# A change to a kernel

A Trainium2 kernel in Tile. Each change is traced through the code before it is run; then its result is given, and at the end why.

## The inputs

The reference program's inputs, by name, type and shape:

~~~text
L0_attn_x: float32 [1, 1024, 512]
L0_attn_Wq: float32 [4096, 512]
L0_attn_Wk: float32 [1024, 512]
L0_attn_Wv: float32 [1024, 512]
L0_attn_Wo: float32 [512, 4096]
L0_attn_q_norm_w: float32 [128]
L0_attn_k_norm_w: float32 [128]
L0_ffn_gate_w: int32 [512, 1792]
L0_ffn_gate_z: int32 [4, 1792]
L0_ffn_gate_s: float32 [4, 1792]
L0_ffn_up_w: int32 [512, 1792]
L0_ffn_up_z: int32 [4, 1792]
L0_ffn_up_s: float32 [4, 1792]
L0_ffn_down_w: int32 [1792, 512]
L0_ffn_down_z: int32 [14, 512]
L0_ffn_down_s: float32 [14, 512]
~~~

## The kernel

This version passes the check below.

~~~python
import math
from contextlib import ExitStack
import numpy as np
import concourse.bass as bass
import concourse.tile as tile
from concourse import mybir
from concourse.masks import make_identity
from concourse._compat import with_exitstack
F32 = mybir.dt.float32
F32R = mybir.dt.float32r
F16 = mybir.dt.float16
BF16 = mybir.dt.bfloat16
I32 = mybir.dt.int32
AF = mybir.ActivationFunctionType
ALU = mybir.AluOpType
AX = mybir.AxisListType
PSUM = bass.MemoryType.PSUM
DRAM = bass.MemoryType.DRAM
P = 128
S = 1024
DM = 512
H = 32
HKV = 8
NH = 4
HD = 128
FF = 1792
NI = FF // P
NT = S // P
HT = NT // 2
KT = DM // P
WARM = 40
QB = 256
NQT = QB // P
MAGIC = 0x5F3759DF
Q_SCALE = 2.0**11
P_SCALE = 2.0**14
V_SCALE = 2.0**14
X_SCALE = 2.0**4
W_SCALE = 2.0**14
FIRST_ORDER = ((3,), (2,), (1,), (0,))
ORDER = ((2,), (3,), (0,), (1,))
LAST_ORDER = ((2,), (3,), (1,), (0,))
AV_LAG = 9
KEYS_STEP = 4
VALUES_STEP = 24
LAST_ROOTS = {1: 24, 0: 36}
LAST_PAIRS = {4: 46, 5: 78, 6: 110, 7: 142, 2: 174, 3: 221, 0: 224, 1: 229}
LAST_QUERIES = {4: 217, 5: 219, 6: 225, 7: 227, 2: 233, 3: 235, 0: 241, 1: 243}
WO_SPLIT = 6
WO_SCALE = 8
WO_LOAD = 10
GATE_LOADS = [211, 219, 235, 251]
GATE_SUMS = [227, 235, 251, 259]
PF_BUFS = 5
P16_BUFS = 5
OH_BUFS = 8
_START = 2 ** (-(2 ** (-(math.log2(H) - 3))))
SLOPES = np.array([_START * _START**i for i in range(H)], dtype=np.float32)
STEEPER = [float(SLOPES[i]) / float(SLOPES[NH - 1]) for i in range(NH)]
@with_exitstack
def attention_gated_by_ffn_kernel(ctx, tc, x, gu_w, gu_z, gu_s, dn_w, dn_z, dn_s, wq, wkv, wo, qnw, knw, out):
    nc = tc.nc
    ve, se, ge, te, sp = nc.vector, nc.scalar, nc.gpsimd, nc.tensor, nc.sync
    const = ctx.enter_context(tc.tile_pool(name="const", bufs=1))
    dram = ctx.enter_context(tc.tile_pool(name="scratch", bufs=1, space=DRAM))
    psum = []
    def ps2(name):
        return psum[0].tile([P, 2, 512], F32, tag="s", name=name)
    def ps1(tag, name):
        return psum[0].tile([P, 512], F32, tag=tag, name=name)
    def rsqrt_seed(v, y):
        ve.tensor_scalar(y.bitcast(I32), v.bitcast(I32), 1, None, ALU.logical_shift_right)
        ve.tensor_scalar(y.bitcast(I32), y.bitcast(I32), -1, MAGIC, ALU.mult, ALU.add)
    def rsqrt(pool, v, y, name, meanwhile):
        t = pool.tile([P, v.shape[1]], F32, name=f"{name}_t")
        se.activation(y, v, AF.Sqrt)
        meanwhile()
        ve.reciprocal(y, y)
        ve.scalar_tensor_tensor(t, v, -0.5, y, ALU.mult, ALU.mult)
        ve.tensor_tensor(t, t, y, ALU.mult)
        ve.scalar_tensor_tensor(y, t, 1.5, y, ALU.add, ALU.mult)
    def split_r(src, hi, lo, meanwhile=lambda: None):
        se.copy(hi, src)
        meanwhile()
        ve.tensor_tensor(lo, src, hi.bitcast(F32) if hi.dtype == F32R else hi, ALU.subtract)
    def mm3(ps, lhs, rhs, first, last):
        (lh, ll), (rh, rl) = lhs, rhs
        te.matmul(ps, lhsT=lh, rhs=rh, start=first, stop=False)
        te.matmul(ps, lhsT=lh, rhs=rl, start=False, stop=False)
        te.matmul(ps, lhsT=ll, rhs=rh, start=False, stop=last)
    ident = const.tile([P, P], F32, name="ident")
    make_identity(nc, ident)
    ones_bf = const.tile([P, P], BF16, name="ones_bf")
    ve.memset(ones_bf, 1.0)
    rv = const.tile([P, HKV], F32, name="rv")
    swo = const.tile([P, HKV], F32, name="swo")
    swo16 = const.tile([P, HKV], BF16, name="swo16")
    sg = const.tile([P, HKV], F32, name="sg")
    isg = const.tile([P, HKV], F32, name="isg")
    rvs = const.tile([P, HKV], F32, name="rvs")
    wn = const.tile([P, HD], F32, name="wn")
    cs = const.tile([P, NH], F32, name="cs")
    rc = const.tile([P, 1], F32, name="rc")
    eps = const.tile([P, 3 * HKV // 2, NH], F32, name="eps")
    steep = const.tile([P, NH], F32, name="steep")
    for i in range(NH):
        ve.memset(steep[:, i : i + 1], (STEEPER[i] / Q_SCALE) ** 2)
    gsT = const.tile([P, NI, 2, KT], F32, name="gsT")
    kd = [dram.tile([P, 2, NT, 2 * HD], F16, name=f"kd{i}") for i in range(HKV // 2)]
    vd = [dram.tile([P, NT, 2 * HD], F16, name=f"vd{g}") for g in range(HKV)]
    qd = [dram.tile([NT, P, 2 * NH * HD], F16, name=f"qd{g}") for g in range(HKV)]
    ald = [dram.tile([1, 2 * HD], F32, name=f"ald{i}") for i in range(HKV // 2)]
    gd = dram.tile([NT, P, DM], F32, name="gd")
    left = ExitStack()
    xp = left.enter_context(tc.tile_pool(name="xnT", bufs=1))
    xth = xp.tile([P, KT, S], F16, name="xth")
    xtl = xp.tile([P, KT, S], F16, name="xtl")
    wp = left.enter_context(tc.tile_pool(name="w", bufs=1))
    wide = ctx.enter_context(tc.tile_pool(name="wide", bufs=2, side="right"))
    ffn = ExitStack()
    fp = ffn.enter_context(tc.tile_pool(name="ffn", bufs=1, side="right"))
    h = fp.tile([P, NI, S], F32, name="h")
    gp = ffn.enter_context(tc.tile_pool(name="gu", bufs=2, side="right"))
    fpsum = ffn.enter_context(tc.tile_pool(name="ffn_psum", bufs=4, space=PSUM))
    def pair(name):
        return fpsum.tile([P, 2, 512], F32, tag="pair", name=name)
    gu_raw, gu_int = {}, {}
    z16 = gp.tile([NI, KT * 256], F16, name="z16", bufs=1)
    pick = gp.tile([NI, NI, P], F16, name="pick", bufs=1)
    def gu_zeros():
        zt = gp.tile([NI, KT, 256], I32, tag="wi", name="zt", bufs=3)
        sp.dma_start(zt, gu_z.rearrange("k n c -> n k c"))
        se.copy(pick, ident[:NI, :NI].unsqueeze(2).to_broadcast([NI, NI, P]))
        se.copy(z16, zt.rearrange("n k c -> n (k c)"))
    def gu_load(it):
        wi = gp.tile([P, KT, 256], I32, tag="wi", name=f"gui{it}", bufs=3)
        if it:
            sp.dma_start(wi, gu_w[it])
        else:
            for m in range(2):
                sp.dma_start(wi[:, :, m * P : m * P + P], gu_w[it][:, :, m * P : m * P + P])
        gu_raw[it] = wi
    def gu_spread(it):
        ps = pair(f"z_ps{it}")
        for k in range(2):
            te.matmul(ps[:, k, :], lhsT=pick[:, it, :], rhs=z16[:, k * 512 : k * 512 + 512], start=True, stop=True)
        gu_raw[it, "z"] = ps.rearrange("p a c -> p (a c)").rearrange("p (k c) -> p k c", k=KT)
    def gu_subtract(it, m=None):
        if it not in gu_int:
            gu_int[it] = gp.tile([P, KT, 256], F16, tag="wq", name=f"guq{it}", bufs=3)
        c = slice(0, 256) if m is None else slice(m * P, m * P + P)
        ve.tensor_tensor(gu_int[it][:, :, c], gu_raw[it][:, :, c], gu_raw[it, "z"][:, :, c], ALU.subtract)
    gu_sums, behind = {}, ([], [])
    def gu_scaled(unit, m, j, ps):
        it, tb = unit
        w = ps.shape[1]
        if j == 0:
            if tb is None or m == 0:
                tag = m if tb is None else (it + tb + 1) % 2
                two = gu_sums[unit, "tile"] = gp.tile([P, 2, S], F32, tag=("gs", "us")[tag], name=f"g{m}_{it}_{tb}")
            else:
                two = gu_sums[unit, "tile"][:, :, 512:]
            for i in range(2):
                gu_sums[unit, m, 2 * i] = two[:, i, :w]
        a = gu_sums[unit, m, j - j % 2]
        scale = gsT[:, it, m, j : j + 1]
        if j % 2 == 0:
            se.activation(a, ps, AF.Copy, scale=scale)
        else:
            ve.scalar_tensor_tensor(a, ps, scale, a, ALU.mult, ALU.add)
    def gu_first(m, banks):
        two = gp.tile([P, 2, S], F32, tag=("gs", "us")[m], name=f"g{m}_first")
        parts = [two[:, 0, :512], two[:, 1, :512], two[:, 0, 512:]]
        for j, a in enumerate(parts):
            se.activation(a, banks[j], AF.Copy, scale=gsT[:, 0, m, j : j + 1])
        gu_sums[(0, 0), m, 0] = parts[0]
        def rest():
            a, b, c = parts
            ve.scalar_tensor_tensor(c, banks[3], gsT[:, 0, m, 3:4], c, ALU.mult, ALU.add)
            ge.tensor_tensor(a, a, b, ALU.add)
            ge.tensor_tensor(a, a, c, ALU.add)
        return rest
    def gu_total(unit, m):
        a = gu_sums[unit, m, 0]
        ge.tensor_tensor(a, a, gu_sums.pop((unit, m, 2)), ALU.add)
    def gu_gate(unit):
        a = gu_sums[unit, 0, 0]
        se.activation(a, a, AF.Silu)
    def gu_h(unit):
        it, tb = unit
        cols = slice(0, S) if tb is None else slice(tb * 512, tb * 512 + 512)
        engine = ge if tb is None and it % 2 else ve
        engine.tensor_tensor(h[:, it, cols], gu_sums.pop((unit, 0, 0)), gu_sums.pop((unit, 1, 0)), ALU.mult)
    def gu_finish(k):
        if behind[k]:
            (gu_gate, gu_h)[k](behind[k].pop(0))
    def gu_unit(it, tb, subtract=None, first=False, halfway=lambda: None, finish=True, meanwhile=lambda: None, total=True):
        unit = (it, tb)
        w = gu_int[it]
        rest = []
        if subtract is not None and tb is not None:
            gu_spread(subtract)
        for m in range(2):
            ws = slice(m * P, m * P + P)
            banks = {}
            for j in range(KT):
                if tb is None:
                    banks[j] = pair(f"gu_ps{it}_{m}_{j}")
                    for x in (xth, xtl):
                        for k in range(2):
                            te.matmul(
                                banks[j][:, k, :], lhsT=w[:, j, ws], rhs=x[:, j, k * 512 : k * 512 + 512], start=x is xth, stop=x is xtl
                            )
                    banks[j] = banks[j].rearrange("p a c -> p (a c)")
                else:
                    if j % 2 == 0:
                        both = pair(f"gu_ps{it}_{tb}_{m}_{j}")
                    banks[j] = both[:, j % 2, :]
                    if not (first and m == 0):
                        for x in (xth, xtl):
                            te.matmul(
                                banks[j], lhsT=w[:, j, ws], rhs=x[:, j, tb * 512 : tb * 512 + 512], start=x is xth, stop=x is xtl
                            )
                    elif j == KT - 1:
                        for c in (0, 256):
                            for x in (xth, xtl):
                                for i in range(KT):
                                    te.matmul(
                                        banks[i][:, c : c + 256], lhsT=w[:, i, ws], rhs=x[:, i, c : c + 256], start=x is xth, stop=x is xtl
                                    )
                if tb is None:
                    gu_scaled(unit, m, j, banks[j])
                elif j % 2 and not first:
                    for i in (j - 1, j):
                        gu_scaled(unit, m, i, banks[i])
                if j == 0 and finish and tb is None:
                    gu_finish(m)
                    if total and m == 1:
                        gu_total(unit, 0)
                if m == 0 and j == (1 if tb is not None else 0) and subtract is not None:
                    if tb is None:
                        gu_spread(subtract)
                    gu_subtract(subtract)
                    if subtract + 3 < NI:
                        gu_load(subtract + 3)
                if m == 0 and j == 1 and tb is None:
                    meanwhile()
            if first:
                rest.append(gu_first(m, banks))
            elif total and not (tb is None and m == 0):
                gu_total(unit, m)
            for _ in range(finish if tb is not None else 0):
                gu_finish(m)
            if m == 0:
                halfway()
        for k in range(2):
            behind[k].append(unit)
        return rest
    mv = [const.tile([P, HT, 2], F32, name=f"mv{i}") for i in range(2)]
    rstd, xs, xn, xt_ps, st = {}, {}, {}, {}, {}
    def ln_load(t):
        if t < HT:
            xs[t] = gp.tile([P, DM], F32, tag="dsi" if t % 2 else "dzi", name=f"xs{t}")
        else:
            k = t - HT
            xs[t] = h[:, NI - 2 + k // 2, (k % 2) * DM : (k % 2 + 1) * DM]
        sp.dma_start(xs[t], x[t * P : (t + 1) * P, :])
    def ln_stats(t):
        st[t] = const.tile([P, 6], F32, tag="st", name=f"st{t}", bufs=3)
        ve.bn_stats(st[t], xs[t])
    def ln_moments(t):
        ve.bn_aggr(mv[t // HT][:, t % HT, :], st.pop(t))
    def ln_rstd(half, meanwhile=lambda: None):
        var = const.tile([P, HT], F32, name=f"var{half}")
        ve.tensor_scalar(var, mv[half][:, :, 1], 1e-5, 1.0 / X_SCALE**2, ALU.add, ALU.mult)
        rstd[half] = const.tile([P, HT], F32, name=f"rstd{half}")
        rsqrt(const, var, rstd[half], f"ln{half}", meanwhile)
    def ln_norm(t):
        half, r = divmod(t, HT)
        xn[t] = gp.tile([P, DM], F32, tag="hl" if t % 2 else "hh", name=f"xn{t}", bufs=3)
        if t in (HT, HT + 1):
            if t == HT:
                shift = const.tile([P, HT], F32, name="shift")
                ve.scalar_tensor_tensor(shift, mv[half][:, :, 0], -1.0, rstd[half], ALU.mult, ALU.mult)
                xn["shift"] = shift
            se.activation(xn[t], xs[t], AF.Identity, bias=xn["shift"][:, r : r + 1], scale=rstd[half][:, r : r + 1])
            return
        ve.tensor_scalar(xn[t], xs[t], mv[half][:, r, 0:1], rstd[half][:, r : r + 1], ALU.subtract, ALU.mult)
    def ln_transpose(t):
        xt_ps[t] = pair(f"xt_ps{t}")[:, 0, :].rearrange("p (j c) -> p j c", j=KT)
        for j in range(KT):
            te.transpose(xt_ps[t][:, j, :], xn[t][:, j * P : j * P + P], ident)
    def ln_split(t):
        cols = slice(t * P, (t + 1) * P)
        split_r(xt_ps[t], xth[:, :, cols], xtl[:, :, cols])
    sp.dma_start(gsT, gu_s.rearrange("p n m k -> p (n m k)"))
    ve.tensor_scalar(gsT, gsT, 1.0 / X_SCALE, None, ALU.mult)
    for t in range(HT):
        ln_load(t)
        if t == 1:
            gu_zeros()
    gu_load(0)
    for t in range(HT, NT):
        ln_load(t)
    gu_load(1)
    gu_load(2)
    warm = pair("warm")[:, 0, :]
    for i in range(WARM):
        te.transpose(warm[:, :P], ident, ident)
    gu_spread(0)
    for t in range(HT):
        ln_stats(t)
        if t:
            ln_moments(t - 1)
    ln_moments(HT - 1)
    ln_rstd(0, lambda: gu_subtract(0, 0))
    for t in range(HT):
        ln_norm(t)
        ln_transpose(t)
    gu_subtract(0, 1)
    for t in range(HT):
        ln_split(t)
    for it in (1, 2):
        gu_spread(it)
        gu_subtract(it)
    for it in (3, 4, 5):
        gu_load(it)
    rest = gu_unit(0, 0, first=True, finish=False)
    for t in range(HT, NT):
        ln_stats(t)
        if t > HT:
            ln_moments(t - 1)
    ln_moments(NT - 1)
    ln_rstd(1)
    for t in range(HT, NT):
        ln_norm(t)
    for f in rest:
        f()
    gu_unit(1, 0, finish=False)
    for t in range(HT, NT):
        ln_transpose(t)
        ln_split(t)
    gu_unit(2, 0, finish=2)
    gu_unit(0, 1, finish=1)
    gu_unit(1, 1, finish=1)
    gu_unit(2, 1, 3, finish=1)
    dn_raw, dn_w_hl, dn_h_hl = {}, {}, {}
    def dn_load(it):
        if it % 2 == 0:
            wi = gp.tile([P, 2, DM], I32, tag="wi", name=f"dni{it}", bufs=3)
            sp.dma_start(wi, dn_w[it * P : (it + 2) * P, :].rearrange("(t p) c -> p t c", p=P))
            dn_raw["pair"] = (wi, wi.bitcast(F32))
        zi = gp.tile([P, DM], I32, tag="dzi", name=f"dnz{it}")
        si = gp.tile([P, DM], F32, tag="dsi", name=f"dns{it}")
        sp.dma_start(zi, dn_z[it].partition_broadcast(P))
        sp.dma_start(si, dn_s[it].partition_broadcast(P))
        dn_raw[it] = tuple(w[:, it % 2, :] for w in dn_raw["pair"]) + (zi, si)
    def dn_dequant(it, engine=ge):
        wi, wf, zi, si = dn_raw[it]
        ve.tensor_tensor(wf, wi, zi, ALU.subtract)
        engine.tensor_tensor(wf, wf, si, ALU.mult)
    def dn_split_w(it):
        if it % 2 == 0:
            wh = gp.tile([P, 2, DM], F32R, tag="wq", name=f"dnh{it}", bufs=3)
            wl = gp.tile([P, 2, DM], F32R, tag="dwl", name=f"dnl{it}")
            dn_w_hl["pair"] = (wh, wl)
        dn_w_hl[it] = tuple(w[:, it % 2, :] for w in dn_w_hl["pair"])
        split_r(dn_raw.pop(it)[1], *dn_w_hl[it])
    def dn_split_h(it, tb):
        hh = gp.tile([P, 512], F32R, tag="hh", name=f"hh{it}_{tb}", bufs=3)
        hl = gp.tile([P, 512], F32R, tag="hl", name=f"hl{it}_{tb}", bufs=3)
        split_r(h[:, it, tb * 512 : tb * 512 + 512], hh, hl)
        dn_h_hl[it, tb] = (hh, hl)
    wo_raw = {}
    def wo_squares_load(g):
        wo_raw[g] = gp.tile([P, NH, DM], F32, tag=("gs", "us")[g % 2], name=f"wo_sq{g}")
        sp.dma_start(wo_raw[g], wo[g * NH * HD : (g + 1) * NH * HD, :].rearrange("(i p) c -> p i c", p=P))
    def wo_squares(g):
        w = wo_raw.pop(g).rearrange("p i c -> p (i c)")
        se.activation(w, w, AF.Square, accum_out=swo[:, g : g + 1])
    qwb = wp.tile([P, HD], F32, name="qwb")
    kwb = wp.tile([P, HD], F32, name="kwb")
    wm = wp.tile([P, 1], F32, name="wm")
    def norm_weights():
        sp.dma_start(qwb, qnw.partition_broadcast(P))
        sp.dma_start(kwb, knw.partition_broadcast(P))
        ve.tensor_tensor(wn, qwb, kwb, ALU.mult)
        ve.tensor_reduce(wm, wn, AX.X, ALU.max, apply_absolute_value=True)
        ve.tensor_scalar(wm, wm, 1e-5, None, ALU.max)
        for i in range(NH):
            ve.tensor_scalar(cs[:, i : i + 1], wm, STEEPER[i] / (Q_SCALE * Q_SCALE * math.sqrt(HD)), None, ALU.mult)
        ve.reciprocal(rc, cs[:, NH - 1 : NH])
        ve.reciprocal(wm, wm)
        ve.tensor_scalar(wn, wn, wm, -Q_SCALE, ALU.mult, ALU.mult)
    clock, finishing = [0], {}
    def finish_step():
        for f in finishing.pop(clock[0], ()):
            f()
        clock[0] += 1
    def defer(steps, f):
        finishing.setdefault(clock[0] + steps, []).append(f)
    def spare(k, name):
        return (ps2 if k else pair)(name)[:, 0, :]
    class Projection:
        def __init__(self, k, kind, i):
            self.k, self.kind, self.i, self.name = k, kind, i, f"{kind}{i}"
            self.n = NH if kind == "q" else 2
            self.f, self.ss, self.inv = {}, {}, {}
            self.by_root = k < 3 * HKV // 2 - 2
        def load(self, j):
            if j == 0:
                self.raw = wide.tile([P, KT, 512], F32, tag="wide", name=f"w{self.name}")
            sp.dma_start(self.raw[:, j], (wq if self.kind == "q" else wkv)[self.i, :, j])
        def squares(self, i):
            if i == 0:
                self.sa = wp.tile([P, NH], F32, tag="sa", name=f"sa_{self.name}")
                self.sb = wp.tile([P, NH], BF16, tag="sb", name=f"sb_{self.name}")
                self.sq = wp.tile([P, KT, 256], BF16, tag="sq", name=f"sq_{self.name}")
            if i < self.n:
                se.activation(
                    self.sq[:, :, :HD], self.raw[:, :, i * HD : (i + 1) * HD], AF.Square, accum_out=self.sa[:, i : i + 1]
                )
                return
            se.copy(self.sb[:, : self.n], self.sa[:, : self.n])
            if self.kind == "kv":
                se.activation(self.sq, self.raw[:, :, 256:512], AF.Square)
        def norms(self):
            n = self.n
            pn = spare(self.k, f"n2_ps{self.k}")
            te.matmul(pn[:, 256 : 256 + n], lhsT=ones_bf, rhs=self.sb[:, :n], start=True, stop=True)
            if self.kind == "kv":
                for j in range(KT):
                    te.matmul(pn[:, :256], lhsT=ones_bf, rhs=self.sq[:, j, :], start=j == 0, stop=j == KT - 1)
            wo = pn[:, 384 : 384 + HKV]
            if self.k == len(projections) - 1:
                te.matmul(wo, lhsT=ones_bf, rhs=swo16, start=True, stop=True)
            self.am = wp.tile([P, NH], F32, tag="am", name=f"am_{self.name}", bufs=2)[:, :n]
            ve.tensor_scalar(self.am, pn[:, 256 : 256 + n], 1.0 / W_SCALE**2, 1e-30, ALU.mult, ALU.max)
            rsqrt_seed(self.am, self.am)
            self.eps = eps[:, self.k, :n]
            ve.scalar_tensor_tensor(self.eps, self.am, 1e-6 * X_SCALE**2, self.am, ALU.mult, ALU.mult)
            if self.kind == "q":
                ve.tensor_tensor(self.eps, self.eps, steep, ALU.mult)
            if self.k == len(projections) - 1:
                wo_factors(wo)
            if self.kind == "kv":
                self.al = wp.tile([P, 256], F32, tag="al", name=f"al{self.i}")
                ve.tensor_scalar(self.al, pn[:, :256], DM * (X_SCALE / V_SCALE) ** 2, 1e-30, ALU.mult, ALU.max)
                rsqrt_seed(self.al, self.al)
        def scale(self):
            if self.kind == "kv":
                sp.dma_start(ald[self.i], self.al[0:1, :])
                wv = self.raw[:, :, 256:512]
                ve.tensor_tensor(wv, wv, self.al.unsqueeze(1).to_broadcast([P, KT, 256]), ALU.mult)
        def factors(self):
            if self.kind == "kv":
                self.ri = wp.tile([P, 2], F32, tag="ri", name=f"ri{self.i}")
                sp.dma_start(self.ri, ald[self.i].rearrange("o (i p) -> p (o i)", p=P))
        def undo(self):
            if self.kind == "kv":
                ve.reciprocal(self.ri, self.ri)
                ve.tensor_scalar(rv[:, 2 * self.i : 2 * self.i + 2], self.ri, 1.0 / X_SCALE, None, ALU.mult)
        def split_head(self, i):
            if i == 0:
                self.wh = wp.tile([P, KT, 512], F16, tag="wh", name=f"wh_{self.name}", bufs=2)
                self.wl = wp.tile([P, KT, 512], F16, tag="wl", name=f"wl_{self.name}", bufs=2)
            c = slice(i * HD, (i + 1) * HD)
            se.activation(self.wh[:, :, c], self.raw[:, :, c], AF.Copy, scale=self.am[:, i : i + 1])
            self.behind(
                lambda: ve.scalar_tensor_tensor(
                    self.wl[:, :, c], self.raw[:, :, c], self.am[:, i : i + 1], self.wh[:, :, c], ALU.mult, ALU.subtract
                )
            )
        def behind(self, f):
            if self.k:
                defer(1, f)
            else:
                f()
        def split_values(self, i):
            s = (slice(None), slice(2 * i, 2 * i + 2), slice(256, 512))
            se.copy(self.wh[s], self.raw[s])
            self.behind(lambda: ve.tensor_tensor(self.wl[s], self.raw[s], self.wh[s], ALU.subtract))
        def tile(self, t):
            n, half, r = self.n, t // HT, t % HT
            if r == 0:
                self.f[half] = fq.tile([P, HT, n, HD], F32, tag="f", name=f"f_{self.name}_{half}", bufs=4)
                self.ss[half] = fq.tile([P, HT, n], F32, tag="ss", name=f"ss_{self.name}_{half}", bufs=3)
                self.jk = wp.tile([P, NH, HD], BF16, tag="jk", name=f"jk_{self.name}_{half}")
            ps = ps1("o" if t % 2 else "m", f"ps_{self.name}_{t}")
            rows = slice(t * P, (t + 1) * P)
            for j in range(KT):
                mm3(ps, (xth[:, j, rows], xtl[:, j, rows]), (self.wh[:, j, :], self.wl[:, j, :]), j == 0, j == KT - 1)
            se.copy(self.f[half][:, r], ps[:, : n * HD].rearrange("p (g d) -> p g d", g=n))
            for i in range(n):
                se.activation(
                    self.jk[:, i],
                    ps[:, i * HD : (i + 1) * HD],
                    AF.Square,
                    scale=STEEPER[i] / Q_SCALE if self.kind == "q" else 1.0,
                    accum_out=self.ss[half][:, r, i : i + 1],
                )
            if self.kind == "kv":
                if t == 0:
                    self.v16 = vp16.tile([P, 2, NT, 2, HD], F16, tag="v16", name=f"v16_{self.i}")
                v16 = self.v16[:, :, t]
                vp = ps[:, 256:512].rearrange("p (g d) -> p g d", g=2)
                se.copy(v16[:, :, 0, :], vp)
                defer(1, lambda: ve.tensor_tensor(v16[:, :, 1, :], vp, v16[:, :, 0, :], ALU.subtract))
                if t == NT - 1:
                    defer(3, self.store_values)
        def store_values(self):
            for i in range(2):
                sp.dma_start(vd[2 * self.i + i], self.v16[:, i].rearrange("p t a d -> p t (a d)"))
        def inverse(self, half):
            m = HT * self.n
            a = fq.tile([P, m], F32, tag="ms", name=f"ms_{self.name}_{half}")
            y = fq.tile([P, m], F32, tag="inv", name=f"inv_{self.name}_{half}")
            w = fq.tile([P, m], F32, tag="nwt", name=f"nwt_{self.name}_{half}")
            ve.scalar_tensor_tensor(
                a.rearrange("p (t g) -> p t g", t=HT),
                self.ss[half],
                1.0 / HD,
                self.eps.unsqueeze(1).to_broadcast([P, HT, self.n]),
                ALU.mult,
                ALU.add,
            )
            self.inv[half] = (y, a, w)
            if not self.by_root:
                rsqrt_seed(a, y)
        def root(self, half):
            y, a, w = self.inv[half]
            se.activation(y, a, AF.Sqrt)
        def newton(self, half, first):
            y, a, w = self.inv[half]
            if first and self.by_root:
                ve.reciprocal(y, y)
            ge.tensor_tensor(w, a, y, ALU.mult)
            ge.tensor_tensor(w, w, y, ALU.mult)
            ge.tensor_scalar(w, w, -0.5, 1.5, ALU.mult, ALU.add)
            ge.tensor_tensor(y, y, w, ALU.mult)
        def normalize(self, t):
            half, r, n = t // HT, t % HT, self.n
            f = self.f[half][:, r]
            ib = self.inv[half][0][:, n * r : n * r + n].unsqueeze(2).to_broadcast([P, n, HD])
            ge.tensor_tensor(f, f, ib, ALU.mult)
        def halves(self, t):
            f = self.f[t // HT][:, t % HT]
            n = self.n
            if self.kind == "q":
                a16 = fq.tile([P, 2, n, HD], F16, tag="a16", name=f"q16_{self.i}_{t}", bufs=5)
                hi, lo = a16[:, 0], a16[:, 1]
            else:
                a16 = fq.tile([P, 2, 2, HD], F16, tag="a16", name=f"k16_{self.i}_{t}", bufs=5)
                hi, lo = a16[:, :, 0, :], a16[:, :, 1, :]
                ve.tensor_tensor(f, f, wn.unsqueeze(1).to_broadcast([P, 2, HD]), ALU.mult)
            ve.tensor_copy(hi, f)
            ve.tensor_tensor(lo, f, hi, ALU.subtract)
            if self.k == len(projections) - 1:
                last_pairs[t] = a16
            else:
                defer(1, lambda: self.transposed(t, a16))
        def transposed(self, t, a16):
            tr = fq.tile([P, 2 * self.n, P], F16, tag="tr", name=f"tr_{self.name}_{t}", bufs=5)
            sp.dma_start_transpose(tr, a16.rearrange("p a g d -> p (a g d)"))
            defer(2, lambda: self.store(t, tr))
        def store(self, t, tr):
            if self.kind == "q":
                sp.dma_start(qd[self.i][t], tr.rearrange("p c t -> p (c t)"))
            else:
                sp.dma_start(kd[self.i][:, :, t, :], tr.rearrange("p (g a) t -> p g (a t)", g=2))
    projections = []
    for pr in range(HKV // 2):
        for kind, i in (("kv", pr), ("q", 2 * pr), ("q", 2 * pr + 1)):
            projections.append(Projection(len(projections), kind, i))
    def prepare(k, t):
        if k < len(projections):
            p = projections[k]
            if t == -1:
                for i in range(p.n + 1):
                    p.squares(i)
            elif t == 1:
                p.norms()
            elif t == 2:
                p.scale()
            elif t == 6:
                p.factors()
            if 2 <= t < 2 + p.n:
                p.split_head(t - 2)
            elif p.kind == "kv" and 4 <= t < 6:
                p.split_values(t - 4)
    def down_begin():
        dn_split_w(0)
        dn_split_h(0, 0)
        dn_dequant(1, ve)
    for it in range(3, NI):
        if it < 3 + 2 * KT:
            projections[(it - 3) // KT].load((it - 3) % KT)
        last = it == NI - 1
        gu_unit(
            it,
            None,
            it + 1 if not last else None,
            meanwhile={NI - 2: lambda: dn_dequant(0, ve), NI - 1: down_begin}.get(it, lambda: None),
            total=not last,
        )
        if it == NI - 5:
            prepare(0, -1)
        if it == NI - 4:
            prepare(0, 1)
        if it == NI - 3:
            dn_load(0)
            dn_load(1)
        if last:
            dn_load(2)
            dn_split_h(0, 1)
    acc = {}
    for it in range(NI):
        for tb in range(2):
            if it == 0:
                two = [pair(f"dn_ps{tb}_{i}") for i in range(2)]
                acc[tb] = [two[i // 2][:, i % 2, :] for i in range(4)]
            if tb == 0:
                if it + 2 < NI:
                    dn_dequant(it + 2)
                if it + 3 < NI:
                    dn_load(it + 3)
                if it + 1 < NI:
                    dn_split_w(it + 1)
            if it + 1 < NI:
                dn_split_h(it + 1, tb)
            wh, wl = dn_w_hl[it]
            hh, hl = dn_h_hl.pop((it, tb))
            for i in range(4):
                c = slice(i * P, i * P + P)
                mm3(acc[tb][i], (hh[:, c], hl[:, c]), (wh, wl), it == 0, it == NI - 1)
            if tb:
                if 0 <= it - 3 < HKV:
                    wo_squares_load(it - 3)
                if 0 <= it - 5 < HKV:
                    wo_squares(it - 5)
                if it in (1, 2):
                    gu_total((NI - 1, None), it - 1)
                elif it == 3:
                    gu_finish(0)
                elif it == 4:
                    gu_finish(1)
                elif it == 5:
                    norm_weights()
                elif NI - 6 <= it < NI - 1:
                    prepare(0, 8 - NI + it)
                if it == NI - 2:
                    prepare(1, -1)
            if it == NI - 1:
                for i in range(4):
                    go = h[:, i, tb * 512 : tb * 512 + 512]
                    se.activation(go, acc[tb][i], AF.Silu)
                    sp.dma_start(gd[tb * 4 + i], go)
    ffn.close()
    psum.append(ctx.enter_context(tc.tile_pool(name="psum", bufs=2, space=PSUM)))
    vp16 = left.enter_context(tc.tile_pool(name="values", bufs=1))
    fq = ctx.enter_context(tc.tile_pool(name="finish", bufs=2, side="right"))
    ap1 = ctx.enter_context(tc.tile_pool(name="attn1", bufs=2, side="right"))
    pt_pool = ctx.enter_context(tc.tile_pool(name="attn_pT", bufs=2, side="right"))
    def queue_half(p, half):
        last = p is projections[-1]
        def due(steps, i, f):
            if last and i is None:
                c = TILES + LAST_ROOTS[half]
            elif last:
                c = TILES + LAST_PAIRS[half * HT + i] - 4
            else:
                c = clock[0] + (i or 0)
            finishing.setdefault(c + steps, []).append(f)
        due(0, None, lambda: p.inverse(half))
        if p.by_root:
            due(1, None, lambda: p.root(half))
            due(2, None, lambda: p.newton(half, True))
        else:
            for i in range(3):
                due((i + 1) // 2, None, lambda i=i: p.newton(half, i == 0))
        later = int(p.by_root)
        for i in range(HT):
            t = half * HT + i
            due(4 + later, i, lambda t=t: p.halves(t))
            due(2 + later, i, lambda t=t: p.normalize(t))
    NB = S // QB
    blocks = [(g, qbs) for g in range(HKV) for qbs in (FIRST_ORDER if g == 0 else ORDER if g < HKV - 1 else LAST_ORDER)]
    units = [(g, qb, hh) for g, qbs in blocks for hh in range(NH) for qb in qbs]
    kT, vT, qT, woh, wol = {}, {}, {}, {}, {}
    trel, pT, oT, wor = {}, {}, {}, {}
    def load_keys(g):
        kT[g] = ap1.tile([P, NT, 2, P], F16, tag="kT", name=f"kT{g}")
        sp.dma_start(kT[g].rearrange("p t a k -> p t (a k)"), kd[g // 2][:, g % 2])
    def load_values(g):
        vT[g] = ap1.tile([P, NT, 2, HD], F16, tag="vT", name=f"vT{g}")
        sp.dma_start(vT[g].rearrange("p t a d -> p t (a d)"), vd[g])
    def load_queries(g, qb):
        qT[g, qb] = ap1.tile([P, NQT, 2, NH, P], F16, tag="qT", name=f"qT{g}_{qb}", bufs=2)
        sp.dma_start(
            qT[g, qb].rearrange("p t a g q -> p t (a g q)"), qd[g][qb * NQT : (qb + 1) * NQT].rearrange("t p c -> p t c")
        )
    last_pairs = {}
    def last_queries(t):
        g, qb = HKV - 1, t // NQT
        if (g, qb) not in qT:
            qT[g, qb] = ap1.tile([P, NQT, 2, NH, P], F16, tag="qT", name=f"qT{g}_{qb}", bufs=2)
        sp.dma_start_transpose(
            qT[g, qb][:, t % NQT].rearrange("p a g q -> p (a g) q"), last_pairs.pop(t).rearrange("p a g d -> p (a g d)")
        )
    def wo_squares_sums():
        ve.tensor_tensor(rvs, rv, rv, ALU.mult)
        ve.tensor_tensor(swo16, rvs, swo, ALU.mult)
    def wo_factors(sums):
        ve.tensor_scalar(sg, sums, 1.0 / W_SCALE**2, 1e-30, ALU.mult, ALU.max)
        rsqrt_seed(sg, sg)
        ve.reciprocal(isg, sg)
        ve.tensor_tensor(rvs, rv, sg, ALU.mult)
    def load_wo(g, i):
        wor[g, i] = late[0].tile([P, DM], F32, tag="wor", name=f"wor{g}_{i}", bufs=4)
        sp.dma_start(wor[g, i], wo[(g * NH + i) * HD : (g * NH + i + 1) * HD, :])
    def scale_wo(g, i):
        ge.tensor_scalar(wor[g, i], wor[g, i], rvs[:, g : g + 1], None, ALU.mult)
    def split_wo(g, i):
        woh[g, i] = late[0].tile([P, DM], F16, tag="woh", name=f"woh{g}_{i}", bufs=5)
        wol[g, i] = late[0].tile([P, DM], F16, tag="wol", name=f"wol{g}_{i}", bufs=5)
        raw = wor.pop((g, i))
        se.copy(woh[g, i], raw)
        ge.tensor_tensor(wol[g, i], raw, woh[g, i], ALU.subtract)
    def relative(g):
        rel = trel[g] = ap1.tile([P, S], F32, tag="trel", name=f"trel{g}")
        if g == 0:
            ge.iota(rel, pattern=[[-1, S]], base=S - P, channel_multiplier=1, allow_small_or_imprecise_dtypes=True)
            ge.affine_select(rel, rel, pattern=[[-1, S]], compare_op=ALU.is_ge, fill=1e20, base=S - P, channel_multiplier=1)
            ge.tensor_scalar(rel, rel, rc, float(SLOPES[NH - 1]), ALU.mult, ALU.mult)
        else:
            ge.tensor_scalar(rel, trel[g - 1], float(SLOPES[g * NH + NH - 1] / SLOPES[g * NH - 1]), None, ALU.mult)
    s_ps, pf, rows16, p16, av_ps, op_ps = {}, {}, {}, {}, {}, {}
    def scores(u, qt):
        g, qb, hh = units[u]
        w = (NQT * qb + qt + 1) * P
        ps = ps2(f"s{u}_{qt}").rearrange("p a c -> p (a c)")
        q = qT[g, qb][:, qt]
        for c0 in range(0, w, 512):
            c1 = min(w, c0 + 512)
            kt = kT[g][:, c0 // P : c1 // P]
            mm3(ps[:, c0:c1], (q[:, 0, hh, :], q[:, 1, hh, :]), (kt[:, :, 0, :], kt[:, :, 1, :]), True, True)
        s_ps[u, qt] = ps[:, :w]
    def biased(u, qt):
        ps = s_ps.pop((u, qt))
        w = ps.shape[1]
        if qt == 0:
            rows16[u] = [ap1.tile([P, NQT], F32, tag=f"row{k}", name=f"row{k}_{u}", bufs=4) for k in range(4)]
        least, total, inverse, scale = rows16[u]
        p = ap1.tile([P, S], F32, tag="pf", name=f"pf{u}_{qt}", bufs=PF_BUFS)[:, :w]
        c = slice(qt, qt + 1)
        g, qb, hh = units[u]
        ve.tensor_tensor_reduce(p, ps, trel[g][:, S - w :], cs[:, hh : hh + 1], 3e38, ALU.add, ALU.min, least[:, c])
        pf[u, qt] = p
    def exponentials(u, qt):
        p, c = pf[u, qt], slice(qt, qt + 1)
        least, total, inverse, scale = rows16[u]
        se.activation(p, p, AF.Exp, bias=least[:, c], scale=-1.0, accum_out=total[:, c])
        pf[u, qt] = p.rearrange("p (t k) -> p t k", k=P)
    def split_hi(u, qt):
        least, total, inverse, scale = rows16[u]
        if qt == 0:
            ve.reciprocal(inverse, total)
            se.activation(scale, inverse, AF.Copy, scale=P_SCALE)
        nk = pf[u, qt].shape[1]
        if units[u][1]:
            p16[u, qt] = ap1.tile([P, NT, 2, P], F16, tag="p16", name=f"p16_{u}_{qt}", bufs=P16_BUFS)[:, :nk]
        elif qt == 0:
            both = ap1.tile([P, NT, 2, P], F16, tag="p16", name=f"p16_{u}", bufs=P16_BUFS)
            both = both.rearrange("p t a k -> p (t a k)")[:, : 4 * NQT * P].rearrange("p (t a i k) -> p t a i k", t=2, a=2, i=NQT)
            ge.memset(both[:, 1, :, 0, :], 0.0)
            for i in range(NQT):
                p16[u, i] = both[:, : i + 1, :, i, :]
            p16[u] = both
        se.activation(p16[u, qt][:, :, 0, :], pf[u, qt], AF.Copy, scale=scale[:, qt : qt + 1])
    def split_lo(u, qt):
        p, h16 = pf.pop((u, qt)), p16.pop((u, qt))
        nk = p.shape[1]
        if qt == 0:
            pool, tag = (wide, "wide") if u % 4 < 2 else (pt_pool, "pT")
            pT[u] = pool.tile([P, NT, 2, QB], F16, tag=tag, name=f"pT{u}", bufs=2)
        hi, lo, scale = h16[:, :, 0, :], h16[:, :, 1, :], rows16[u][3][:, qt : qt + 1]
        ve.scalar_tensor_tensor(lo, p, scale, hi, ALU.mult, ALU.subtract)
        if u in p16:
            if qt == NQT - 1:
                sp.dma_start_transpose(
                    pT[u][:, :NQT].rearrange("p t a (i q) -> p (t a i) q", i=NQT),
                    p16.pop(u).rearrange("p t a i k -> p (t a i k)"),
                )
            return
        sp.dma_start_transpose(
            pT[u][:, :nk, :, qt * P : qt * P + P].rearrange("p t a q -> p (t a) q"), h16.rearrange("p t a k -> p (t a k)")
        )
    def values(u, part, between):
        g, qb, hh = units[u]
        nk = NQT * (qb + 1)
        if part == 0:
            av_ps[u] = ps1("o", f"av{u}")[:, :QB]
        ps = av_ps[u]
        per = nk // NQT
        for kt in range(part * per, part * per + per):
            if kt % per == per - 1:
                between()
            c0 = max(0, kt - NQT * qb) * P
            mm3(
                ps[:, c0:],
                (vT[g][:, kt, 0, :], vT[g][:, kt, 1, :]),
                (pT[u][:, kt, 0, c0:], pT[u][:, kt, 1, c0:]),
                kt == 0,
                kt == nk - 1,
            )
    def heads_hi(u):
        oh = late[0].tile([P, QB], F16, tag="oh", name=f"oh{u}", bufs=OH_BUFS)
        ol = late[0].tile([P, QB], F16, tag="ol", name=f"ol{u}", bufs=OH_BUFS)
        se.activation(oh, av_ps[u], AF.Copy, scale=1.0 / P_SCALE)
        oT[units[u]] = (oh, ol)
    def heads_lo(u):
        oh, ol = oT[units[u]]
        ve.scalar_tensor_tensor(ol, av_ps.pop(u), 1.0 / P_SCALE, oh, ALU.mult, ALU.subtract)
    final = blocks[-1][0], blocks[-1][1][0]
    def out_proj(g, qb, i, part):
        if part == 0:
            op_ps[g, qb, i] = last_ps[i] if (g, qb) == final else ps1("m", f"op{g}_{qb}_{i}")
        oh, ol = oT[g, qb, part]
        cols = slice(i * P, i * P + P)
        mm3(op_ps[g, qb, i], (oh[:, cols], ol[:, cols]), (woh[g, part], wol[g, part]), part == 0, part == NH - 1)
    gates = {}
    def gate_load(qb):
        gx = fq.tile([P, 2, NQT, DM], F32, tag="f", name=f"gx{qb}", bufs=4)
        t0 = qb * NQT
        sp.dma_start(gx[:, 0], gd[t0 : t0 + NQT].rearrange("t p c -> p t c"))
        sp.dma_start(gx[:, 1], x[t0 * P : (t0 + NQT) * P, :].rearrange("(t p) c -> p t c", p=P))
        gates[qb] = gx
    def gate_partial(qb, i):
        gx, yt = gates[qb], y_[0][:, qb * NQT + i, :]
        ge.tensor_tensor(yt, yt, gx[:, 0, i], ALU.mult)
        ge.tensor_tensor(yt, yt, gx[:, 1, i], ALU.add)
    def accumulate(g, qb, i, other=False):
        ps = op_ps.pop((g, qb, i))
        t = qb * NQT + i
        yt = y_[0][:, t, :]
        undo = isg[:, g : g + 1]
        if g == 0:
            ve.tensor_scalar(yt, ps, undo, None, ALU.mult)
        elif g < HKV - 1:
            ve.scalar_tensor_tensor(yt, ps, undo, yt, ALU.mult, ALU.add)
        else:
            gt = gates[qb][:, 0, i]
            ve.scalar_tensor_tensor(gt, ps, undo, gt, ALU.mult, ALU.mult)
            (ge if other else ve).tensor_tensor(gt, gt, yt, ALU.add)
            sp.dma_start(out[t * P : (t + 1) * P, :], gt)
    order = [(u, qt) for u in range(len(units)) for qt in range(NQT)]
    nn, BS = len(order), NH * NQT
    op_at, acc_at, q_at, op_first = {}, {}, {}, {}
    begin, free = 0, 0
    for k, (g, qbs) in enumerate(blocks[:-1]):
        steps = BS * len(qbs)
        for qb, lead in zip(blocks[k + 1][1], (6, 10) if steps > BS else (2, 5)):
            q_at.setdefault(begin + lead, []).append((blocks[k + 1][0], qb))
        begin += steps
        due = begin + AV_LAG + 1
        n, taken, done = max(free, due), 0, 0
        op_first.setdefault(g, n)
        for qb in qbs:
            for i in range(NQT):
                for part in range(NH):
                    op_at.setdefault(n, []).append((g, qb, i, part))
                    if part == NH - 1:
                        acc_at.setdefault(n + 1, []).append((g, qb, i))
                    taken, done = taken + 1, done + 1
                    if taken == 2 or n < due + done:
                        n, taken = n + 1, 0
        free = n + (taken > 0)
    late, y_ = [], []
    TILES = NT * len(projections)
    def at(n):
        return order[n] if 0 <= n < nn else None
    stages = {biased: 0, exponentials: 0, split_hi: 0, split_lo: 0}
    def advance(stage, n):
        while stages[stage] <= n and at(stages[stage]):
            stage(*at(stages[stage]))
            stages[stage] += 1
    def early_tile(c):
        if c % 2 == 0:
            scores(*at(c // 2))
        for stage, lag in ((biased, 1), (exponentials, 2), (split_hi, 5), (split_lo, 6)):
            if (c - lag) >= 0 and (c - lag) % 2 == 0:
                advance(stage, (c - lag) // 2)
    def step(n):
        nonlocal last_ps
        if n < nn:
            u, qt = order[n]
            g, qb, hh = units[u]
            for due in q_at.get(n, ()):
                if due[0] < HKV - 1:
                    load_queries(*due)
            for t, due in LAST_QUERIES.items():
                if due == n:
                    last_queries(t)
            if g + 1 < HKV:
                if n % (NB * BS) == KEYS_STEP:
                    relative(g + 1)
                    load_keys(g + 1)
                elif n % (NB * BS) == VALUES_STEP:
                    load_values(g + 1)
            scores(u, qt)
        done = at(n - AV_LAG - 1)
        done = done[0] if done and done[1] == NQT - 1 else None
        if done is not None:
            heads_hi(done)
        for stage, lag in ((biased, 1), (exponentials, 1), (split_hi, NQT + 1), (split_lo, NQT + 2)):
            advance(stage, n - lag)
        if done is not None:
            heads_lo(done)
        if n < nn + AV_LAG + 1:
            for due in acc_at.get(n, ()):
                accumulate(*due)
        finish_step()
        def project():
            for due in op_at.get(n, ()):
                out_proj(*due)
        if at(n - AV_LAG):
            values(*at(n - AV_LAG), project)
        else:
            project()
        if done is not None and units[done][:2] == final:
            g, qb, hh = units[done]
            if hh == 0:
                last_ps = [ps2(f"op_last{i}")[:, 0, :] for i in range(NQT)]
            for i in range(NQT):
                out_proj(g, qb, i, hh)
            if hh == NH - 1:
                for due in acc_at.get(nn + AV_LAG + 1, ()):
                    accumulate(*due, other=True)
                for i in range(NQT):
                    accumulate(g, qb, i)
        if n in GATE_LOADS:
            gate_load(LAST_ORDER[GATE_LOADS.index(n)][0])
        for i in range(NQT):
            if n - i in GATE_SUMS:
                gate_partial(LAST_ORDER[GATE_SUMS.index(n - i)][0], i)
        for lead, act in ((WO_SPLIT, split_wo), (WO_SCALE, scale_wo), (WO_LOAD, load_wo)):
            for g, first in op_first.items():
                if n + lead - first in range(0, 2 * NH, 2):
                    act(g, (n + lead - first) // 2)
    last_ps = None
    relative(0)
    for k, p in enumerate(projections):
        if k == len(projections) - 3:
            load_keys(0)
            load_values(0)
            for qb in blocks[0][1]:
                load_queries(0, qb)
        for t in range(NT):
            prepare(k + 1, t)
            if k + 2 < len(projections):
                if t < KT:
                    projections[k + 2].load(t)
                n = projections[k + 2].n
                for i in (range(n + 1)[: n // 2], range(n + 1)[n // 2 : n - n // 4], range(n + 1)[n - n // 4 :])[t - 5] if t >= 5 else ():
                    projections[k + 2].squares(i)
            if t == HT:
                p.undo()
            if (k, t) == (len(projections) - 3, HT + 1):
                wo_squares_sums()
            row = t if k < len(projections) - 1 else (t + HT) % NT
            p.tile(row)
            finish_step()
            if t % HT == HT - 1:
                queue_half(p, row // HT)
            c = (k - len(projections) + 2) * NT + t
            if c >= 0:
                for due in q_at.get(c // 2, ()) if c % 2 == 0 else ():
                    load_queries(*due)
                if c == 2 * KEYS_STEP:
                    relative(1)
                    load_keys(1)
                early_tile(c)
    left.close()
    late.append(ctx.enter_context(tc.tile_pool(name="attn2", bufs=2)))
    y_.append(late[0].tile([P, NT, DM], F32, name="y", bufs=1))
    for n in range(NT, nn + AV_LAG + 1):
        step(n)
def kernel(**inputs):
    import concourse.bacc as bacc
    from concourse.bass_utils import run_bass_kernel_spmd
    a = {n: np.asarray(v) for n, v in inputs.items()}
    gu = np.stack([a["L0_ffn_gate_w"].reshape(KT, P, NI, P), a["L0_ffn_up_w"].reshape(KT, P, NI, P)], axis=3)
    gs = np.stack([a["L0_ffn_gate_s"].reshape(KT, NI, P), a["L0_ffn_up_s"].reshape(KT, NI, P)], axis=2)
    wq = a["L0_attn_Wq"].T.reshape(KT, P, HKV, NH * HD)
    wk = a["L0_attn_Wk"].T.reshape(KT, P, HKV // 2, 2 * HD)
    wv = a["L0_attn_Wv"].T.reshape(KT, P, HKV // 2, 2 * HD)
    laid = {
        "x": a["L0_attn_x"].reshape(S, DM),
        "gu_w": gu.transpose(2, 1, 0, 3, 4).reshape(NI, P, KT, 2 * P),
        "gu_z": np.stack([a["L0_ffn_gate_z"].reshape(KT, NI, P), a["L0_ffn_up_z"].reshape(KT, NI, P)], axis=2).reshape(KT, NI, 2 * P),
        "gu_s": gs.transpose(3, 1, 2, 0),
        "dn_w": a["L0_ffn_down_w"],
        "dn_z": a["L0_ffn_down_z"],
        "dn_s": a["L0_ffn_down_s"],
        "wq": wq.transpose(2, 1, 0, 3),
        "wkv": np.concatenate([wk, wv], axis=3).transpose(2, 1, 0, 3),
        "wo": a["L0_attn_Wo"].T,
        "qnw": a["L0_attn_q_norm_w"],
        "knw": a["L0_attn_k_norm_w"],
    }
    nc = bacc.Bacc("TRN2", target_bir_lowering=False, num_devices=1)
    arrays, args = {}, []
    for name, v in laid.items():
        v = np.ascontiguousarray(v)
        arrays[f"in_{name}"] = v
        args.append(nc.dram_tensor(f"in_{name}", v.shape, mybir.dt.from_np(v.dtype), kind="ExternalInput").ap())
    args.append(nc.dram_tensor("out_y", (S, DM), F32, kind="ExternalOutput").ap())
    ET = mybir.EngineType
    with tile.TileContext(nc) as tc, tc.manual_schedule(engines={ET.PE, ET.DVE, ET.Activation, ET.Pool, ET.SP}):
        attention_gated_by_ffn_kernel(tc, *args)
    r = run_bass_kernel_spmd(nc, [arrays], core_ids=[0])
    return np.asarray(r.results[0]["out_y"]).reshape(1, S, DM)
~~~

## The check

Each version is built for the chip and then run in the instruction-level simulator with its race detector on. The run must end, and the outputs must be finite and agree with the reference within bounds. A version can fail by a data race, a semaphore race, a deadlock, NaN or inf, wrong values, a read of memory that it has not written, or a refusal by the build. The simulator fills memory that was never written with NaN and refuses most reads of bytes that still belong to an earlier tile. Tile gives a tile its slot at its first write; tiles of one tag take their slots in the order in which the code first writes them, while other ready work may be reordered; a deadlock over slots is found when the kernel is built.

## Change 1, to the kernel above

~~~diff
--- before.py
+++ after.py
@@ -44,7 +44,9 @@
 KEYS_STEP = 4
 VALUES_STEP = 24
 LAST_ROOTS = {1: 24, 0: 36}
-LAST_PAIRS = {4: 46, 5: 78, 6: 110, 7: 142, 2: 174, 3: 221, 0: 224, 1: 229}
+LAST_PAIRS = {4: 108, 5: 124, 6: 140, 7: 156, 2: 172, 3: 221, 0: 224, 1: 229}
+LATE_ROOTS = 32
+LATE_PAIRS = [44, 60, 76, 92]
 LAST_QUERIES = {4: 217, 5: 219, 6: 225, 7: 227, 2: 233, 3: 235, 0: 241, 1: 243}
 WO_SPLIT = 6
 WO_SCALE = 8
@@ -484,7 +486,7 @@
             n, half, r = self.n, t // HT, t % HT
             if r == 0:
                 self.f[half] = fq.tile([P, HT, n, HD], F32, tag="f", name=f"f_{self.name}_{half}", bufs=4)
-                self.ss[half] = fq.tile([P, HT, n], F32, tag="ss", name=f"ss_{self.name}_{half}", bufs=3)
+                self.ss[half] = fq.tile([P, HT, n], F32, tag="ss", name=f"ss_{self.name}_{half}", bufs=4)
                 self.jk = wp.tile([P, NH, HD], BF16, tag="jk", name=f"jk_{self.name}_{half}")
             ps = ps1("o" if t % 2 else "m", f"ps_{self.name}_{t}")
             rows = slice(t * P, (t + 1) * P)
@@ -513,9 +515,9 @@
                 sp.dma_start(vd[2 * self.i + i], self.v16[:, i].rearrange("p t a d -> p t (a d)"))
         def inverse(self, half):
             m = HT * self.n
-            a = fq.tile([P, m], F32, tag="ms", name=f"ms_{self.name}_{half}")
-            y = fq.tile([P, m], F32, tag="inv", name=f"inv_{self.name}_{half}")
-            w = fq.tile([P, m], F32, tag="nwt", name=f"nwt_{self.name}_{half}")
+            a = fq.tile([P, m], F32, tag="ms", name=f"ms_{self.name}_{half}", bufs=4)
+            y = fq.tile([P, m], F32, tag="inv", name=f"inv_{self.name}_{half}", bufs=4)
+            w = fq.tile([P, m], F32, tag="nwt", name=f"nwt_{self.name}_{half}", bufs=4)
             ve.scalar_tensor_tensor(
                 a.rearrange("p (t g) -> p t g", t=HT),
                 self.ss[half],
@@ -663,22 +665,25 @@
     pt_pool = ctx.enter_context(tc.tile_pool(name="attn_pT", bufs=2, side="right"))
     def queue_half(p, half):
         last = p is projections[-1]
+        late = p is projections[-2] and half == 1
         def due(steps, i, f):
-            if last and i is None:
+            if late:
+                c = TILES + (LATE_ROOTS if i is None else LATE_PAIRS[i] - 4)
+            elif last and i is None:
                 c = TILES + LAST_ROOTS[half]
             elif last:
                 c = TILES + LAST_PAIRS[half * HT + i] - 4
             else:
                 c = clock[0] + (i or 0)
             finishing.setdefault(c + steps, []).append(f)
-        due(0, None, lambda: p.inverse(half))
+        due(int(p.by_root), None, lambda: p.inverse(half))
         if p.by_root:
-            due(1, None, lambda: p.root(half))
-            due(2, None, lambda: p.newton(half, True))
+            due(2, None, lambda: p.root(half))
+            due(4, None, lambda: p.newton(half, True))
         else:
             for i in range(3):
                 due((i + 1) // 2, None, lambda i=i: p.newton(half, i == 0))
-        later = int(p.by_root)
+        later = 3 * p.by_root
         for i in range(HT):
             t = half * HT + i
             due(4 + later, i, lambda t=t: p.halves(t))
@@ -777,6 +782,11 @@
                 p16[u, i] = both[:, : i + 1, :, i, :]
             p16[u] = both
         se.activation(p16[u, qt][:, :, 0, :], pf[u, qt], AF.Copy, scale=scale[:, qt : qt + 1])
+    def transpose_pairs(dst, pairs):
+        if clock[0] < TILES:
+            defer(1, lambda: sp.dma_start_transpose(dst, pairs))
+        else:
+            sp.dma_start_transpose(dst, pairs)
     def split_lo(u, qt):
         p, h16 = pf.pop((u, qt)), p16.pop((u, qt))
         nk = p.shape[1]
@@ -787,12 +797,12 @@
         ve.scalar_tensor_tensor(lo, p, scale, hi, ALU.mult, ALU.subtract)
         if u in p16:
             if qt == NQT - 1:
-                sp.dma_start_transpose(
+                transpose_pairs(
                     pT[u][:, :NQT].rearrange("p t a (i q) -> p (t a i) q", i=NQT),
                     p16.pop(u).rearrange("p t a i k -> p (t a i k)"),
                 )
             return
-        sp.dma_start_transpose(
+        transpose_pairs(
             pT[u][:, :nk, :, qt * P : qt * P + P].rearrange("p t a q -> p (t a) q"), h16.rearrange("p t a k -> p (t a k)")
         )
     def values(u, part, between):
@@ -950,11 +960,6 @@
     last_ps = None
     relative(0)
     for k, p in enumerate(projections):
-        if k == len(projections) - 3:
-            load_keys(0)
-            load_values(0)
-            for qb in blocks[0][1]:
-                load_queries(0, qb)
         for t in range(NT):
             prepare(k + 1, t)
             if k + 2 < len(projections):
@@ -965,6 +970,12 @@
                     projections[k + 2].squares(i)
             if t == HT:
                 p.undo()
+                if k == len(projections) - 3:
+                    load_keys(0)
+                    for qb in blocks[0][1]:
+                        load_queries(0, qb)
+                elif k == len(projections) - 2:
+                    load_values(0)
             if (k, t) == (len(projections) - 3, HT + 1):
                 wo_squares_sums()
             row = t if k < len(projections) - 1 else (t + HT) % NT
~~~

### Trace

1. Hunks in order.
   - Constants: `LAST_PAIRS` moves rows 4 to 7 and 2; `LATE_ROOTS` and `LATE_PAIRS` are new.
   - `tile`: tag `ss` goes from 3 to 4 bufs.
   - `inverse`: tags `ms`, `inv`, `nwt` go from 2 to 4 bufs.
   - `queue_half`: the second half of `projections[-2]` gets its own clock; root projections run inverse/root/newton at +1/+2/+4 (was 0/+1/+2), with `later` 3 (was 1).
   - `transpose_pairs`: the transposes of `split_lo` are deferred while `clock[0] < TILES`. Touches `p16`, and `pT` in tags `wide` and `pT`.
   - `load_keys(0)` and `load_queries(0, 3)` move to k=9, t=4; `load_values(0)` to k=10, t=4.

2. Clock. `TILES` = 8·12 = 96. `p.tile` at (k, t) runs before `finish_step`, which pops clock 8k+t. `step(8)` pops 96, so an entry at 96+x runs in step x+8. No new entry is queued in the past: half 1 of k=10 is queued at clock 88 and its earliest entry is 128.

3. Are root stages still in order? For queue clock q: inverse q+1, root q+2, newton q+4, normalize q+5+i, halves q+7+i. `self.inv[half]` is set before root and newton read it, and newton precedes normalize. Non-root (k=10, 11) keeps inverse 0, newton 0, 1, 1, normalize 2+i, halves 4+i. Within the clock-q list, inverse is inserted before the first newton. Closed.

4. Late half (q6, rows 4 to 7). Inverse runs at 128 (step 40), newton at 128 and 129, normalize at 96+42=138 and later, halves at 96+44, 60, 76, 92, which are steps 52, 68, 84, 100. By then `left.close()` has run. Does anything read a closed tile? `inverse` reads `self.ss` (pool `finish`) and `self.eps` (const, its own k slice); `halves` of kind q reads only `f`. Neither `wp` nor `xp` appears.
   The last store to `qd[6]` runs at step 100+1+2=103. Group 6 begins at 6·32=192 and its first query load is at 184+2=186. Written before read.

5. Last projection. Halves of rows 4, 5, 6, 7, 2 run at steps 116, 132, 148, 164, 180; 3, 0, 1 at 229, 232, 237. The inverses run at clocks 120 and 132, long before the first normalize (202). `LAST_QUERIES` reads them at 217, 219, 225, 227, 233, 235, 241, 243, each after its writer. `a16` with 5 bufs holds 4, 5, 6, 7, 2; row 3 at 229 finds row 4 released at 217, row 0 has 5's slot, row 1 has 6's. The late q6 pairs each leave one step after their write, before 116. No cycle.

6. Tag `f`, 4 bufs. A root half allocated at c0 is queued at c0+4; its last halves run at c0+4+10=c0+14. The allocations at c0+4, +8, +12 make four live; the next is at c0+16. That closes with two clocks to spare.
   At the end: q7 half 1 is allocated at clock 88 with kv3 half 1, q6 half 0 and q6 half 1 live, four in all, since kv3 half 0 ended at 86. At 92 q7 half 0 is allocated; kv3 half 1 ended at 90 and q6 half 0 at 91. The `gate_load` tiles at steps 211, 219, 235 meet only q7 half 0 (until 237), four in all; the fourth, at 251, comes after it. Closed.

7. Tags `a16` and `tr` where kv3 half 1 (halves 87 to 90) now overlaps q6 half 0 (88 to 91). At clock 89 two pairs are written while two from 88 are still live: 4 of 5. Their `transposed` entries follow in the same list. For `tr`, at clock 91 stores inserted at 89 come before transposes inserted at 90, leaving kv6, q1, kv7, q2: 4 of 5. Could a slot wait point at a later SP instruction? Not with at most four live.

8. Tags `ss`, `ms`, `inv`, `nwt`. `ss` live together late: q6 half 1, q7 half 1, q7 half 0, three of 4. A root `inv` lives from q+2 to q+8, with other inverses at q+5 and q+9, so two or three are live. Late: q7 half 1 (120), q6 half 1 (128), q7 half 0 (132), three of 4. With the old 2 bufs this would have jammed; with 4 it does not.

9. Space. The growth is 64 + 3·128 = 448 bytes. Early attention, bytes per partition:
   - const about 2592, `xp` 16384;
   - `wp`: 1056 + 64 + 2048 + 64 + 1024 + 32 + 16384 + 1024 = 21696;
   - `v16` 8192; `wide` 16384;
   - `finish`: 32768 + 256 + 768 + 10240 + 10240 = 54272;
   - `attn1`: 4·8192 + 2·20480 + 512 = 74240;
   - `pT` 16384.

   The total is 210144. The Trainium skill's SBUF page gives about 208 KiB usable, so about 2,700 remain. Later `attn2` (8192 + 10240 + 8192 + 16384 = 43008) replaces a larger left side. It fits.

10. Deferred transposes. `early_tile(c)` runs after `finish_step`, with clock 81+c. `split_lo` of index j runs at c=2j+6, so its transpose is popped in tile c=2j+8. For j=0 that is c=8; for j=4 (c=14, clock 95) it is clock 96, inside `step(8)`. `dst` and `pairs` are function arguments, so nothing is rebound. `p16` of index j is allocated at c=2j+5 with 5 bufs, so its slot is not wanted before the pop. The j=4 transpose uses `pt_pool` and `attn1`, neither closed by `left.close()`.
    Does `pT[0]` in tag `wide` collide with raw weights? The last weights, k=11, are read by `split_head(3)` at k=10, t=5, whose deferred part runs at clock 86 (t=6). `pT[0]` is first written at c=8, later than that. The first order of the tag stays raw, u=0, u=1.
    Does `values` read it early? `values(0, 0)` is in step 9; `pT[0]` is complete at c=10, clock 90. For u=2, index 5 is issued directly in step 9, after index 4's in step 8; `values(2, ...)` starts at step 13.

11. Transposes in flight: every one comes from `sp`, so the two-stream corruption in the Trainium skill's DMA page does not arise. DMAs on one queue are not ordered by the queue, but each reader follows its writer in program order, and dependencies are tracked from that.

12. Moved loads. `kT[0]` and `qT[0, 3]` are written at k=9, t=4 and first read by `scores` at c=0 (k=10, t=0). `vT[0]` is written at k=10, t=4 and first read in step 9. Their sources `kd[0]`, `qd[0]`, `vd[0]` come from projections 0 and 1, stored long before. `kd[3]` is now stored up to clock 90+1+2=93; its first reader is `load_keys(6)` at step 164.

13. Names and types: `late` inside `queue_half` is local and does not touch the list `late`; `3 * p.by_root` is an integer. Engines and operands of all moved instructions are unchanged.

14. Weighing: ring counts, written-before-read order and space all close. The riskiest new access is the deferred first write of `pT[u]` across the end of the projections; `defer(1, ...)` lands it at clock 96 at the latest, before `values` in step 9. The forecast is a pass, with the thin space margin and SP slot waits as the remaining doubt.

Verdict before the run: it passes the check (chance of passing: 88 in 100).

### Result

The version passed the check. It also gave the right result on a Trainium2 chip.

## Why change 1 passed

A near version deadlocked:

~~~text
DeadlockException: Deadlock detected!
Tile inv_q7_0_6223 (needed by I-6226, InstTensorScalarPtr from kernel.py::74) is waiting for a slot of tag 'inv' of pool 'finish' (bufs=2); all of that tag's slots are held by inv_q6_1_6074, inv_q7_1_5836.
Tile s23_0_6296 (needed by I-6297, InstMatmult from kernel.py::90) is waiting for a slot of tag 's' of pool 'psum' (bufs=2); all of that tag's slots are held by s22_0_6207, s22_1_6251.
If the tiles on a line above must be live at the same time, raise bufs= for their tag or give some of them another tag.
  line 1030, in kernel: with tile.TileContext(nc) as tc, tc.manual_schedule(engines={ET.PE, ET.DVE, ET.Activation, ET.Pool, ET.SP}):
~~~

From that version to this one:

~~~diff
--- before.py
+++ after.py
@@ -487,5 +487,5 @@
             if r == 0:
                 self.f[half] = fq.tile([P, HT, n, HD], F32, tag="f", name=f"f_{self.name}_{half}", bufs=4)
-                self.ss[half] = fq.tile([P, HT, n], F32, tag="ss", name=f"ss_{self.name}_{half}", bufs=3)
+                self.ss[half] = fq.tile([P, HT, n], F32, tag="ss", name=f"ss_{self.name}_{half}", bufs=4)
                 self.jk = wp.tile([P, NH, HD], BF16, tag="jk", name=f"jk_{self.name}_{half}")
             ps = ps1("o" if t % 2 else "m", f"ps_{self.name}_{t}")
@@ -516,7 +516,7 @@
         def inverse(self, half):
             m = HT * self.n
-            a = fq.tile([P, m], F32, tag="ms", name=f"ms_{self.name}_{half}")
-            y = fq.tile([P, m], F32, tag="inv", name=f"inv_{self.name}_{half}")
-            w = fq.tile([P, m], F32, tag="nwt", name=f"nwt_{self.name}_{half}")
+            a = fq.tile([P, m], F32, tag="ms", name=f"ms_{self.name}_{half}", bufs=4)
+            y = fq.tile([P, m], F32, tag="inv", name=f"inv_{self.name}_{half}", bufs=4)
+            w = fq.tile([P, m], F32, tag="nwt", name=f"nwt_{self.name}_{half}", bufs=4)
             ve.scalar_tensor_tensor(
                 a.rearrange("p (t g) -> p t g", t=HT),
~~~

The easiest break is the `inv` ring. The second half of `projections[-2]` now runs its inverse at clock 96+32 = 128. The last projection's two run at 96+24 = 120 and 96+36 = 132. A tile of this tag lives until its last `normalize`. By `LATE_PAIRS`, q6's ends at 96+92-4+2 = 186. By `LAST_PAIRS`, row 7 of q7 ends at 96+156-4+2 = 250. So at 132 three `inv` tiles must be live. `tag="inv", ... bufs=4` holds them.

The near version had two slots. Its message says `inv_q7_0_6223` waits while `inv_q6_1_6074` and `inv_q7_1_5836` hold both. The waiting I-6226 is likely the shift in `rsqrt_seed`, the first write of `y`. The releasing `normalize` calls come later in the program, behind work that needs this Vector queue to move. The second line follows: `s23_0_6296` needs a score bank that `biased` frees, and likely that `biased` is behind I-6226.

`ms` and `nwt` are last used by `newton`, at 121 for q7's second half, and `ss` counts three tiles at most. By count their increases are not needed (not run). The rule, from the message and the code: a tag needs as many slots as tiles whose lives must overlap.

The trace in hindsight. The forecast was right. Step 8 decided it: `inv` at 120, 128 and 132 is "three of 4", and it predicted the jam with two slots that the near version showed. One count in step 8 is loose: for the root projections it says "two or three are live", but a root `inv` ends at q+8 and the inverse after next comes at q+9, so at most two overlap in program order; the verdict does not rest on it. Recounted and agreeing: the late clocks of steps 4 and 5, four live `f` tiles, 448 bytes of growth, the 210144 total, and the clock 96 pop of the index 4 transpose. Step 14 ranked the deferred `pT[u]` transpose as riskiest; the near run points to the `inv` ring instead. The result settles its doubts on space and SP slot waits. Values on hardware are settled only by the chip run.

To carry over. When a change postpones part of a producer and consumer chain past later members of the same tag, list each tile's first write and last access on the new clock and compare the overlap with that tag's `bufs`. Count each tag alone, since `inv` outlives `ms` and `nwt`.
